# A change to a kernel

A Trainium2 kernel in raw Bass. Each change is traced through the code before it is run; then its result is given, and at the end why.

## The inputs

From the reference program:

~~~python
kernel_name = 'mk_seq_preln_d1_jaxref_r4_d991a8'
_drawn_inputs = setup_inputs
def setup_inputs(seed: int=0):
    np.random.seed(seed)
    _w = jnp.asarray
    def _L0_attn_setup():
        import jax, jax.numpy as jnp
        import numpy as np
        D_MODEL = 256
        N_HEADS = 16
        D_K = D_MODEL // N_HEADS
        THETA = 10000.0
        def _rope(x, pos):
            half = D_K // 2
            inv_freq = THETA ** (-jnp.arange(0, half, dtype=jnp.float32) * 2.0 / D_K)
            ang = pos[:, None].astype(jnp.float32) * inv_freq[None, :]
            cos, sin = (jnp.cos(ang), jnp.sin(ang))
            x1, x2 = (x[..., 0::2], x[..., 1::2])
            r1 = x1 * cos - x2 * sin
            r2 = x1 * sin + x2 * cos
            out = jnp.stack([r1, r2], axis=-1).reshape(x.shape)
            return out
        key = jax.random.key(seed)
        ks = jax.random.split(key, 5)
        b, s = (4, 512)
        sc = 1.0 / np.sqrt(D_MODEL)
        return {'x': jax.random.normal(ks[0], (b, s, D_MODEL), dtype=jnp.float32), 'Wq': jax.random.normal(ks[1], (D_MODEL, D_MODEL), dtype=jnp.float32) * sc, 'Wk': jax.random.normal(ks[2], (D_MODEL, D_MODEL), dtype=jnp.float32) * sc, 'Wv': jax.random.normal(ks[3], (D_MODEL, D_MODEL), dtype=jnp.float32) * sc, 'Wo': jax.random.normal(ks[4], (D_MODEL, D_MODEL), dtype=jnp.float32) * sc}
    _L0_attn_in = _L0_attn_setup()
    def _L0_ffn_setup():
        import jax, jax.numpy as jnp
        import numpy as np
        INT8_MAX = 127.0
        def _absmax_scale(x, axes):
            amax = jnp.max(jnp.abs(x), axis=axes, keepdims=True)
            return jnp.maximum(amax, 1e-12) / INT8_MAX
        key = jax.random.key(seed)
        k1, k2 = jax.random.split(key)
        lhs = jax.random.normal(k1, (4, 2048, 256), dtype=jnp.float32)
        rhs = jax.random.normal(k2, (256, 256), dtype=jnp.float32)
        return {'lhs': lhs, 'rhs': rhs}
    _L0_ffn_in = _L0_ffn_setup()
    _d = {'L0_attn_x': _L0_attn_in['x'], 'L0_attn_Wq': _L0_attn_in['Wq'], 'L0_attn_Wk': _L0_attn_in['Wk'], 'L0_attn_Wv': _L0_attn_in['Wv'], 'L0_attn_Wo': _L0_attn_in['Wo'], 'L0_ffn_rhs': _L0_ffn_in['rhs']}
    _x0 = _d['L0_attn_x']
    _d['L0_attn_x'] = jax.random.normal(jax.random.fold_in(jax.random.key(seed), 1), (8, 1024, 256), dtype=_x0.dtype)
    del _x0
    return _d
def setup_inputs(seed=0):
    import zlib
    import numpy as np
    out = dict(_drawn_inputs(seed))
    spreads = {}
    factors = {}
    for name, (base, spread) in spreads.items():
        noise = np.random.default_rng([zlib.crc32(name.encode()), seed]).standard_normal(out[name].shape)
        drawn = base * np.exp(spread * noise) if base else spread * noise
        out[name] = jnp.asarray(drawn.astype(out[name].dtype))
    for name, factor in factors.items():
        out[name] = (out[name] * factor).astype(out[name].dtype)
    return out
~~~

## The kernel

This version passes the check below. Parts that the changes do not touch are left out, as marked.

~~~python
from contextlib import ExitStack
import numpy as np
import concourse.bass as bass
from concourse import mybir
F32 = mybir.dt.float32
BF16 = mybir.dt.bfloat16
ALU = mybir.AluOpType
ACT = mybir.ActivationFunctionType
AX = mybir.AxisListType
RMAX = bass.bass_isa.ReduceOp.max
P = 128
B, S, D = 8, 1024, 256
HEADS, DK = 16, 16
KH = D // P
SB = S // P
GH = 4
GROUPS = HEADS // GH
HH = P // DK
STACK = 6 * DK
BANK = 512
CHUNKS = S // BANK
EPS = 1e-5
MAGIC = 1.5 * 2.0 ** 23
NEG = -1e38
# ... lines 25 to 33 stand in the diff
DIAGONAL = [n for n, (c, kb) in enumerate(COMBOS) if span(c, kb)[2]]
def max_fills():
    out = []
    for qb in range(SB):
# ... lines 38 to 53 stand in the diff
        return g + 2, range(first, first + FILLS_AT[ci])
# ... lines 55 to 80 stand in the diff
PROLOGUE = [("xt", n) for n in range(4)] + [("qk", n) for n in range(8)] + [("v", n) for n in range(4)]
class Body:
    def __init__(self, b, tail, ahead, used_before):
        self.b, self.tail, self.ahead, self.used_before = b, tail, ahead, used_before
    def side(self, g, ci):
        for kind, n in SIDE.get((g, ci), []):
            if kind in OF_NEXT and not self.ahead or kind in OF_LAST and not self.tail:
                continue
            if kind == "mx" and g == GROUPS - 1 and not self.ahead:
                continue
            yield kind, n
    def order(self):
        return [(g, kind, n) for g in range(GROUPS) for ci in range(NC) for kind, n in self.side(g, ci)]
    def use(self, g, kind, n):
        return self.used_before + self.order().index((g, kind, n))
# ... lines 96 to 101 left out
END_USES = LAST.used_before + len(LAST.order())
def middle(b):
    return Body(b, True, True, PROLOGUE_USES + len(FIRST.order()) + (b - 1) * MID_USES)
def attention_quantised_kernel(nc, x, wqT, wkT, wvT, woT, rhs, cosT, sinT, out):
# ... lines 106 to 108 left out
    q_scratch = nc.dram_tensor("q_scratch", [B, 3, D, S], BF16, kind="Internal").ap()
    k_scratch = nc.dram_tensor("k_scratch", [B, 3, D, S], BF16, kind="Internal").ap()
# ... lines 111 to 113 left out
    with ExitStack() as ctx:
        def sb(name, shape, dt):
            return ctx.enter_context(nc.sbuf_tensor(name, shape, dt))
        def psum(name, shape, dt):
            return ctx.enter_context(nc.psum_tensor(name, shape, dt))
        def sem(name):
            return ctx.enter_context(nc.semaphore(name))
# ... lines 121 to 129 stand in the diff
        ident_b = sb("ident_b", [P, P], BF16)
        mask = sb("mask", [P, GH, P], BF16)
        minus_half = sb("minus_half", [P, SB], F32)
        xt = sb("xt", [P, SB, D], F32)
# ... lines 134 to 138 left out
        raw = [sb(f"raw_{z}", [P, S], F32) for z in "qk"]
        swapped = [sb(f"swapped_{z}", [P, S], F32) for z in "qk"]
        rotated = sb("rotated", [P, BANK], F32)
        parts = [sb(f"parts_{z}", [P, 3, S], BF16) for z in "qk"]
        v_all = sb("v_all", [P, SB, D], F32)
        stack = [[sb(f"stack_{z}{g}", [P, GH, S], BF16) for g in range(GROUPS)] for z in "qk"]
        v_unit = [sb(f"v_unit{n}", [P, SB, GH, 2 * DK], F32) for n in range(2)]
        probs = [sb(f"probs{n}", [P, GH, BANK], F32) for n in range(2)]
        maxima = sb("maxima", [P, 2, SB, GH], F32)
        neg_max = sb("neg_max", [P, SB, GH], F32)
        neg_max_parts = sb("neg_max_parts", [P, SB, GH, 2], BF16)
        max_rows = sb("max_rows", [2 * GH, S], BF16)
# ... lines 151 to 153 left out
        sums = sb("sums", [HH * SB, P], F32)
        recips = sb("recips", [P, S], F32)
        res = sb("res", [P, SB, D], F32)
        stats2 = sb("stats2", [P, 2, 6], F32)
        mean_var2 = sb("mean_var2", [P, 2, 2], F32)
        var_eps2 = sb("var_eps2", [P, 2], F32)
        rstd2 = sb("rstd2", [P, 2], F32)
        xn2 = sb("xn2", [P, 2, D], F32)
# ... lines 162 to 172 stand in the diff
        weights_loaded = sem("weights_loaded")
        tables_loaded = sem("tables_loaded")
        consts_f = sem("consts_f")
        consts_ready = sem("consts_ready")
# ... lines 177 to 191 left out
        max_taken = sem("max_taken")
        neg_max_step = sem("neg_max_step")
        max_rows_placed = sem("max_rows_placed")
        scores_ready = sem("scores_ready")
        exp_done = sem("exp_done")
        diagonal_masked = sem("diagonal_masked")
        values_added = sem("values_added")
# ... lines 199 to 211 left out
        def positive(value):
            return not isinstance(value, int) or value > 0
        block = ctx.enter_context(nc.Block())
        @block.sync
        def _(sp):
            def load_x(n):
                sp.dma_start(xt[:, :, :], x_v[n]).then_inc(x_loaded, 16)
# ... lines 219 to 226 left out
            def load_stack(n, g):
# ... lines 228 to 230 left out
                if positive(GROUPS * (n - 1) + g + 1):
                    sp.wait_ge(scores_ready, STEPS * (GROUPS * (n - 1) + g + 1))
# ... lines 233 to 238 left out
                for i in range(GH):
                    sp.dma_start(stack[0][g][STACK:STACK + 2, i, :], no_max[:, :]).then_inc(stack_loaded[g], 16)
            def move_out(b, g, body=None):
                sp.wait_ge(o_copied, 2 * (GROUPS * b + g + 1))
                sp.sem_inc(passed, 1)
                if body is not None:
                    sp.wait_ge(side_ready, body.use(1, "wo", 3) + 1)
# ... lines 246 to 251 left out
            def load_sums(b, h):
                for n in range(2):
                    sp.wait_ge(o_moved[n], 16 * (GH + 1) * (2 * b + h + 1))
                src = sum_scratch[b, HH * h:HH * (h + 1), :].rearrange("h (n s) -> (h n) s", s=P)
                sp.dma_start(sums[:, :], src).then_inc(sums_loaded, 16)
            def spread_recips(b, h):
                sp.wait_ge(sums_inverted, 2 * b + h + 1)
                dst = rec_scratch[b, HH * h:HH * (h + 1), :].rearrange("h (n s) -> (h n) s", s=P)
                sp.dma_start(dst, sums[:, :]).then_inc(recips_stored, 16)
# ... lines 261 to 268 left out
            def load_residual(n):
                if positive(64 * n):
                    sp.wait_ge(out_stored, 64 * n)
                sp.dma_start(res[:, :, :], x_v[n]).then_inc(res_loaded, 16)
            def store_out(n, j):
                sp.wait_ge(out_ready, 4 * n + j + 1)
                sp.dma_start(out_v[n, :, 2 * j:2 * j + 2, :], res[:, 2 * j:2 * j + 2, :]).then_inc(out_stored, 16)
            def run(body):
# ... lines 277 to 279 left out
                if body.tail:
# ... lines 281 to 286 left out
                    load_residual(b - 1)
                    load_stack(b, 3)
                if body.ahead:
# ... lines 290 to 300 stand in the diff
                if body.ahead:
                    store_parts(b + 1, 0, 1)
# ... lines 303 to 308 stand in the diff
                    swap_pairs(1, 0, body.emptied("qk", 5))
                    swap_pairs(1, 1, body.emptied("qk", 7))
                move_out(b, 2)
            load_x(0)
            for w, src in ((wq, wqT), (wk, wkT), (wv, wvT), (wo, woT), (rhs_f, rhs)):
# ... lines 314 to 317 left out
            for h in range(2):
                for z in range(2):
                    swap_pairs(h, z, PROLOGUE.index(("qk", 4 * h + 2 * z + 1)) + 1)
# ... lines 321 to 332 left out
            for j in range(4):
                store_out(B - 1, j)
            sp.wait_ge(out_stored, 64 * B)
            for z in range(2):
                sp.wait_ge(parts_stored[z], 32 * B)
            for n in range(2):
                sp.wait_ge(o_moved[n], 16 * (GH + 1) * 2 * B)
# ... lines 340 to 359 stand in the diff
                q0, w, diagonal = span(c, kb)
                if ci == 0:
                    pe.wait_ge(v_unit_ready, u + 1)
# ... lines 363 to 369 stand in the diff
                    last = nc.tensor.matmul(o_bank[32 * i:32 * (i + 1), q0 - BANK * c:q0 - BANK * c + w],
                                            v_unit[g % 2][:, kb, i, :], probs[ci % 2][:, i, 0:w],
                                            start=(kb == 0), stop=(kb == 4 * c + 3), skip_group_check=True)
                last.then_inc(values_added, 1)
            def max_scores(b, g, f):
                qb, _, h0, heads, k0, kw, diagonal = FILLS[f]
# ... lines 376 to 384 stand in the diff
                for i in range(heads):
                    last = nc.tensor.matmul(bank[:, i, :], stack[0][g][:, h0 + i, P * qb:P * (qb + 1)],
                                            stack[1][g][:, h0 + i, k0:k0 + kw],
                                            start=not diagonal and i == 0, stop=True, skip_group_check=True)
                last.then_inc(max_scores_ready, 1)
            def side(kind, n, use):
                if positive(use):
                    pe.wait_ge(side_free, use)
                half = side_bank[:, :].rearrange("p (s n) -> p s n", s=2)
                if kind == "xt":
                    for s in range(2):
                        for k in range(KH):
                            last = nc.tensor.transpose(side_bank[:, P * (2 * k + s):P * (2 * k + s + 1)],
                                                       xt[:, 2 * n + s, P * k:P * (k + 1)], ident_f[:, :])
                elif kind == "qk":
                    h, z, c = n // 4, n // 2 % 2, n % 2
                    for k in range(KH):
                        last = nc.tensor.matmul(side_bank[:, :], (wq, wk)[z][:, k, P * h:P * (h + 1)],
                                                xnT[:, k, BANK * c:BANK * (c + 1)], start=(k == 0), stop=(k == KH - 1))
                elif kind == "v":
                    for s in range(2):
                        for k in range(KH):
                            last = nc.tensor.matmul(half[:, s, :], xnT[:, k, P * (2 * n + s):P * (2 * n + s + 1)],
                                                    wv[:, k, :], start=(k == 0), stop=(k == KH - 1))
                elif kind == "mx":
                    for t in range(4):
                        lhs = neg_max_parts[:, 4 * n + t, :, :].rearrange("p h a -> p (h a)")
                        last = nc.tensor.matmul(side_bank[0:2 * GH, P * t:P * (t + 1)], lhs, ident_b[:, :],
                                                start=True, stop=True)
                elif kind == "wo":
                    for s in range(2):
                        for k in range(KH):
                            last = nc.tensor.matmul(half[:, s, :], attn[:, k, P * (2 * n + s):P * (2 * n + s + 1)],
                                                    wo[:, k, :], start=(k == 0), stop=(k == KH - 1))
# ... lines 419 to 425 stand in the diff
                        for k in range(KH):
                            last = nc.tensor.matmul(half[:, s, :], quantT[:, s, k, :], rhs_8[:, k, :],
                                                    start=(k == 0), stop=(k == KH - 1))
                last.then_inc(side_ready, 1)
            def side_wait(kind, n, element, unit):
                if kind == "xt":
                    pe.wait_ge(xn_ready, SB * element + 2 * n + 2)
                elif kind == "mx":
                    pe.wait_ge(neg_max_step, 3 * unit + 3)
                elif kind == "wo":
                    pe.wait_ge(attn_scaled, 2 * (element + 1))
                elif kind == "tq":
                    pe.wait_ge(tail_step, 13 * (4 * element + n + 1))
            def run(body):
                b = body.b
                for g in range(GROUPS):
                    for ci in range(NC):
                        if ci + 1 < NC:
                            nxt = (b, g, ci + 1)
                        elif g + 1 < GROUPS:
                            nxt = (b, g + 1, 0)
                        else:
                            nxt = (b + 1, 0, 0) if body.ahead else None
# ... lines 449 to 470 stand in the diff
            for use, (kind, n) in enumerate(PROLOGUE):
                side_wait(kind, n, 0, 0)
                side(kind, n, use)
            for f in range(NF):
                max_scores(0, 0, f)
            for f in range(EARLY):
                max_scores(0, 1, f)
# ... lines 478 to 485 stand in the diff
            run(LAST)
            for n in range(4):
                for step, kind in enumerate(OF_LAST):
                    side_wait(kind, n, B - 1, 0)
                    side(kind, n, END_USES + 3 * n + step)
        @block.scalar
        def _(act):
# ... lines 493 to 504 stand in the diff
                if positive(NC * u + (NC if c else 4)):
                    act.wait_ge(values_added, NC * u + (NC if c else 4))
                if c == 0:
                    if positive(16 * (GH + 1) * (2 * b + g // 2)):
                        act.wait_ge(o_moved[g % 2], 16 * (GH + 1) * (2 * b + g // 2))
                nc.scalar.activation(o_raw[g % 2][:, BANK * c:BANK * (c + 1)], o_bank[:, :], ACT.Copy)\
                    .then_inc(o_copied, 1)
            def empty(kind, n, use, element, unit):
                act.wait_ge(side_ready, use + 1)
                if kind == "xt":
                    src = side_bank[:, :].rearrange("p (k n) -> p k n", k=KH)
                    nc.scalar.activation(xnT[:, :, 2 * P * n:2 * P * (n + 1)], src, ACT.Copy).then_inc(side_free, 1)
                elif kind == "qk":
                    h, z, c = n // 4, n // 2 % 2, n % 2
                    before = ROPE_HALF * (2 * element + h - 1) + 2 * ROPE_OPS * (z + 1)
                    if not (isinstance(element, int) and element == 0 and h == 0):
                        if positive(before):
                            act.wait_ge(rope_step, before)
                    nc.scalar.activation(raw[z][:, BANK * c:BANK * (c + 1)], side_bank[:, :], ACT.Copy)\
                        .then_inc(side_free, 1)
                elif kind == "v":
                    if positive(GROUPS * element):
                        act.wait_ge(v_unit_ready, GROUPS * element)
                    src = side_bank[:, :].rearrange("p (s n) -> p s n", s=2)
                    nc.scalar.activation(v_all[:, 2 * n:2 * n + 2, :], src, ACT.Copy).then_inc(side_free, 1)
                else:
                    if positive(16 * GH * unit):
                        act.wait_ge(max_rows_placed, 16 * GH * unit)
                    nc.scalar.activation(max_rows[:, BANK * n:BANK * (n + 1)], side_bank[0:2 * GH, :], ACT.Copy)\
                        .then_inc(side_free, 1)
                    if n == 1:
                        act.wait_ge(side_free, use + 1)
                        g = place_group[0]
                        for i in range(GH):
                            act.dma_start(stack[0][g][STACK:STACK + 2, i, :], max_rows[2 * i:2 * i + 2, :])\
                                .then_inc(max_rows_placed, 16)
            place_group = [0]
            def run(body):
                b = body.b
                for g in range(GROUPS):
                    for ci in range(NC):
                        exps(b, g, ci)
                        if ci == 0 and g > 0:
                            copy_o(b, g - 1, 1)
                        elif ci == 0 and body.tail:
                            copy_o(b - 1, GROUPS - 1, 1)
                        if ci == 4:
                            copy_o(b, g, 0)
                        if ci > 0:
                            for kind, n in body.side(g, ci - 1):
                                if kind in BY_SCALAR:
                                    place_group[0] = (g + 1) % GROUPS
                                    empty(kind, n, body.use(g, kind, n), b + 1, GROUPS * b + g + 1)
            for use, (kind, n) in enumerate(PROLOGUE):
                empty(kind, n, use, 0, 0)
            for n in range(2):
                empty("mx", n, len(PROLOGUE) + n, 0, 0)
            run(FIRST)
            with act.Fori(1, B - 1) as b:
                run(middle(b))
# ... lines 565 to 567 left out
        def _(dve):
            def take_max(b, g, f):
                qb, part, h0, heads, _, kw, _ = FILLS[f]
                n = NF * (GROUPS * b + g) + f
                if f == 0:
# ... lines 573 to 579 stand in the diff
                u = GROUPS * b + g
                dve.wait_ge(max_taken, NF * (u + 1))
                nc.vector.tensor_reduce(neg_max[:, :, :], maxima[:, :, :, :].rearrange("p a q h -> p q h a"),
                                        AX.X, ALU.max, negate=True).then_inc(neg_max_step, 1)
                dve.wait_ge(neg_max_step, 3 * u + 1)
                if positive(16 * GH * u):
                    dve.wait_ge(max_rows_placed, 16 * GH * u)
                nc.vector.tensor_copy(neg_max_parts[:, :, :, 0], neg_max[:, :, :]).then_inc(neg_max_step, 1)
                dve.wait_ge(neg_max_step, 3 * u + 2)
                nc.vector.tensor_tensor(neg_max_parts[:, :, :, 1], neg_max[:, :, :], neg_max_parts[:, :, :, 0],
                                        ALU.subtract).then_inc(neg_max_step, 1)
            def statistics(n, k):
                if k == 0:
                    dve.wait_ge(x_loaded, 16 * (n + 1))
                    if positive(17 * n):
                        dve.wait_ge(norm_step, 17 * n)
                    if positive(SB * n):
                        dve.wait_ge(xn_ready, SB * n)
                for s in range(4 * k, 4 * k + 4):
                    nc.vector.bn_stats(stats[:, s, :], xt[:, s, :]).then_inc(norm_step, 1)
                if k == 1:
                    if positive(17 * n + SB):
# ... lines 602 to 605 left out
                    if positive(17 * n + 2 * SB):
# ... lines 607 to 609 left out
            def normalise(n, k):
                dve.wait_ge(rstd_ready, n + 1)
                for s in range(4 * k, 4 * k + 4):
                    nc.vector.tensor_scalar(xt[:, s, :], xt[:, s, :], mean_var[:, s, 0:1], rstd[:, s:s + 1],
                                            ALU.subtract, ALU.mult).then_inc(xn_ready, 1)
            def invert_sums(b, h):
                dve.wait_ge(sums_loaded, 16 * (2 * b + h + 1))
                nc.vector.reciprocal(sums[:, :], sums[:, :]).then_inc(sums_inverted, 1)
            def scale_attn(b, h):
                dve.wait_ge(recips_loaded, 16 * HH * (2 * b + h + 1))
                for n in range(2):
                    dve.wait_ge(o_moved[n], 16 * (GH + 1) * (2 * b + h + 1))
                nc.vector.tensor_tensor(attn[:, h, :], attn[:, h, :], recips[:, :], ALU.mult).then_inc(attn_scaled, 1)
            half = side_bank[:, :].rearrange("p (s n) -> p s n", s=2)
            def add_attention(n, j, use):
                t = 13 * (4 * n + j)
                dve.wait_ge(side_ready, use + 1)
# ... lines 627 to 630 left out
                dve.wait_ge(side_free, use + 1)
                if positive(t):
# ... lines 633 to 641 left out
            def quantise(n, j):
                t = 13 * (4 * n + j)
                dve.wait_ge(rstd2_ready, 4 * n + j + 1)
                for s in range(2):
                    nc.vector.tensor_scalar(xn2[:, s, :], res[:, 2 * j + s, :], mean_var2[:, s, 0:1],
                                            rstd2[:, s:s + 1], ALU.subtract, ALU.mult).then_inc(tail_step, 1)
                dve.wait_ge(tail_step, t + 7)
                nc.vector.tensor_reduce(row_amax[:, :], xn2[:, :, :], AX.X, ALU.max, apply_absolute_value=True)\
                    .then_inc(tail_step, 1)
                dve.wait_ge(tail_step, t + 8)
                nc.vector.tensor_scalar(row_scale[:, j, :], row_amax[:, :], 1e-12, 1.0 / 127.0, ALU.max, ALU.mult)\
                    .then_inc(tail_step, 1)
                dve.wait_ge(tail_step, t + 9)
                nc.vector.reciprocal(row_inv[:, :], row_scale[:, j, :]).then_inc(tail_step, 1)
                dve.wait_ge(tail_step, t + 10)
                for s in range(2):
# ... lines 658 to 664 stand in the diff
                nc.vector.tensor_scalar(quantT[:, :, :, :], side_b16, -127.0, None, ALU.max).then_inc(side_free, 1)
            def finish_rows(n, j, use):
                dve.wait_ge(side_ready, use + 1)
                if positive(4 * n + j):
                    dve.wait_ge(out_ready, 4 * n + j)
                for s in range(2):
                    last = nc.vector.scalar_tensor_tensor(out=ff_out[:, s, :], in0=half[:, s, :],
                                                          scalar=row_scale[:, j, s:s + 1], in1=rhs_scale[:, :],
                                                          op0=ALU.mult, op1=ALU.mult)
                last.then_inc(side_free, 1)
                dve.wait_ge(side_free, use + 1)
                rows = res[:, 2 * j:2 * j + 2, :]
                nc.vector.tensor_tensor(rows, rows, ff_out[:, :, :], ALU.add).then_inc(out_ready, 1)
            def run(body):
                b = body.b
                for g in range(GROUPS):
                    for ci in range(NC):
# ... lines 682 to 688 stand in the diff
                            if kind == "wo":
                                add_attention(b - 1, n, use)
                            elif kind == "tq":
                                copy_quantT(use)
                            elif kind == "ff":
                                finish_rows(b - 1, n, use)
                        for kind, n in VECTOR_SIDE.get((g, ci), []):
# ... lines 696 to 698 left out
                                normalise(b + 1, n)
                            elif kind == "sums" and (n == 0 or body.tail):
                                invert_sums(b - n, n)
                            elif kind == "scale" and (n == 0 or body.tail):
# ... lines 703 to 709 stand in the diff
            nc.vector.memset(maxima[:, 1, 0:4, :], NEG).then_inc(presets_ready, 1)
            nc.vector.memset(no_max[:, :], 0.0).then_inc(presets_ready, 1)
            for g in range(GROUPS):
                nc.vector.memset(stack[0][g][STACK:P, :, :], 0.0).then_inc(presets_ready, 1)
# ... lines 714 to 731 stand in the diff
            dve.wait_ge(rhs_step, 6)
            nc.vector.tensor_scalar(rhs_8[:, :, :], rhs_f[:, :, :], 127.0, -127.0, ALU.min, ALU.max)\
                .then_inc(rhs_step, 1)
            dve.wait_ge(presets_ready, 2 + GROUPS)
            for f in range(NF):
# ... lines 737 to 746 left out
            for n in range(4):
                use = END_USES + 3 * n
                add_attention(B - 1, n, use)
                quantise(B - 1, n)
                copy_quantT(use + 1)
                finish_rows(B - 1, n, use + 2)
        @block.gpsimd
        def _(pool):
            def power(n):
                pool.wait_ge(norm_step, 17 * (n + 1))
                if positive(SB * n):
# ... lines 758 to 763 left out
            def rope(n, h, k):
# ... lines 765 to 769 left out
                if op == 0:
# ... lines 771 to 773 left out
                    args = (r, r, cos_t[:, cols], ALU.mult)
                elif op == 1:
                    args = (w, w, sin_t[:, cols], ALU.mult)
# ... lines 777 to 779 left out
                elif op == 3:
                    if positive(16 * (2 * n + h)):
                        pool.wait_ge(parts_stored[z], 16 * (2 * n + h))
                    args = (parts[z][:, 0, cols], r, w, ALU.add)
                elif op == 4:
                    pool.wait_ge(rope_step, t + 4)
                    args = (r, rotated[:, :], parts[z][:, 0, cols], ALU.subtract)
                elif op == 5:
                    args = (parts[z][:, 1, cols], rotated[:, :], parts[z][:, 0, cols], ALU.subtract)
                else:
                    pool.wait_ge(rope_step, t + 6)
                    args = (parts[z][:, 2, cols], r, parts[z][:, 1, cols], ALU.subtract)
                nc.gpsimd.tensor_tensor(*args).then_inc(rope_step, 1)
            def lay_out_values(b, g, emptied):
                u = GROUPS * b + g
                if emptied is not None:
                    pool.wait_ge(side_free, emptied)
                    pool.sem_inc(passed, 1)
                if positive(NC * (u - 1)):
                    pool.wait_ge(values_added, NC * (u - 1))
                pool.sem_inc(passed, 1)
                src = v_all[:, :, GH * DK * g:GH * DK * (g + 1)].rearrange("p k (h d) -> p k h d", d=DK)
# ... lines 802 to 808 stand in the diff
                                        pattern=[[0, GH], [1, P]], channel_multiplier=-1)\
                    .then_inc(diagonal_masked, 1)
            def run(body):
                b = body.b
                for g in range(GROUPS):
                    k = 0
                    for ci in range(NC):
# ... lines 816 to 823 left out
                        for kind, n in body.side(g, ci):
                            if kind == "wo":
                                power2(b - 1, n)
                        if g in ROPE_AT and body.ahead:
                            for _ in range(ROPE_AT[g][ci]):
# ... lines 829 to 837 left out
            for g in range(GROUPS):
                nc.gpsimd.memset(stack[1][g][STACK:P, :, :], 0.0).then_inc(consts_f, 1)
            pool.wait_ge(consts_f, 6 + GROUPS)
            for g in range(GROUPS):
                nc.gpsimd.memset(stack[1][g][STACK:STACK + 2, :, :], 1.0).then_inc(consts_f, 1)
# ... lines 843 to 847 left out
            nc.gpsimd.affine_select(out=mask[:, :, :], in_=mask[:, :, :], compare_op=ALU.is_ge, fill=NEG, base=0,
                                    pattern=[[0, GH], [-1, P]], channel_multiplier=1).then_inc(consts_f, 1)
            pool.wait_ge(consts_f, 9 + 2 * GROUPS)
# ... lines 851 to 857 stand in the diff
                if h == 0:
                    lay_out_values(0, 0, len(PROLOGUE))
            run(FIRST)
            with pool.Fori(1, B - 1) as b:
# ... lines 862 to 895 left out
~~~

## The check

Each version is built for the chip and then run in the instruction-level simulator with its race detector on. The run must end, and the outputs must be finite and agree with the reference within bounds. A version can fail by a data race, a semaphore race, a deadlock, NaN or inf, wrong values, a read of memory that it has not written, or a refusal by the build. The simulator fills memory that was never written with NaN and refuses most reads of bytes that still belong to an earlier tile.

## Change 1, to the kernel above

~~~diff
--- before.py
+++ after.py
@@ -25,9 +25,11 @@
 THETA = 10000.0
 Q_PARTS = (0, 1, 2, 0, 1, 0)
 K_PARTS = (0, 0, 0, 1, 1, 2)
-COMBOS = [(c, kb) for c in range(CHUNKS) for kb in range(4 * (c + 1))]
+COMBOS = [(0, kb) for kb in range(4)] + [(1, kb) for kb in (0, 4, 1, 5, 2, 6, 3, 7)]
 NC = len(COMBOS)
-STEPS = 2 * NC
+STEPS = GH * NC
+RING = 3
+assert STEPS % RING == 0
 def span(c, kb):
     q0 = max(BANK * c, P * kb)
     return q0, BANK * (c + 1) - q0, P * kb >= BANK * c
@@ -38,16 +40,16 @@
         ranges = [(0, 0, P * (qb + 1))] if qb < 4 else [(0, 0, BANK), (1, BANK, P * (qb + 1) - BANK)]
         for part, k0, kw in ranges:
             per = min(GH, BANK // kw)
-            per = {1: 1, 2: 2, 3: 2, 4: 4}[per] if kw != 3 * P else 1
+            per = 1 if kw >= 3 * P else 2 if kw == 2 * P or qb == 0 else 4
             for h0 in range(0, GH, per):
                 out.append((qb, part, h0, per, k0, kw, k0 + kw == P * (qb + 1)))
     return out
 FILLS = max_fills()
 NF = len(FILLS)
-FILLS_AT = [4, 3, 2, 1, 4, 4, 5, 4, 4, 3, 2, 2]
+FILLS_AT = [4, 3, 2, 1, 4, 4, 5, 3, 4, 2, 5, 2]
 AHEAD = 8
 EARLY = sum(FILLS_AT[AHEAD:])
-assert sum(FILLS_AT) == NF == 38 and len(FILLS_AT) == NC
+assert sum(FILLS_AT) == NF and NF % RING == 0 and len(FILLS_AT) == NC
 def fills_at(g, ci):
     if ci >= AHEAD:
         first = sum(FILLS_AT[AHEAD:ci])
@@ -55,26 +57,25 @@
     first = EARLY + sum(FILLS_AT[:ci])
     return g + 1, range(first, first + FILLS_AT[ci])
 SIDE = {
-    (0, 5): [("xt", 0)], (0, 6): [("xt", 1)], (0, 7): [("xt", 2)], (0, 8): [("mx", 0), ("mx", 1)],
-    (0, 9): [("xt", 3)], (0, 10): [("qk", 0)],
-    (1, 0): [("qk", 1)], (1, 1): [("qk", 2)], (1, 2): [("wo", 0)], (1, 3): [("qk", 3)],
-    (1, 4): [("tq", 0), ("wo", 1)], (1, 5): [("ff", 0)], (1, 6): [("tq", 1), ("wo", 2)],
-    (1, 7): [("ff", 1)], (1, 8): [("mx", 0), ("mx", 1), ("tq", 2)], (1, 9): [("ff", 2), ("wo", 3)],
-    (1, 11): [("tq", 3)],
-    (2, 0): [("ff", 3)], (2, 1): [("qk", 4)], (2, 4): [("qk", 5)], (2, 5): [("qk", 6)], (2, 6): [("qk", 7)],
-    (2, 8): [("mx", 0), ("mx", 1)],
+    (0, 5): [("xt", 0)], (0, 6): [("xt", 1)], (0, 7): [("xt", 2)], (0, 8): [("mx", 0)], (0, 9): [("mx", 1)],
+    (0, 10): [("xt", 3)], (0, 11): [("qk", 0)],
+    (1, 0): [("qk", 1)], (1, 1): [("qk", 2)], (1, 2): [("wo", 0)], (1, 3): [("qk", 3)], (1, 4): [("wo", 1)],
+    (1, 5): [("wo", 2)], (1, 6): [("tq", 0)], (1, 7): [("ff", 0)], (1, 8): [("mx", 0)], (1, 9): [("mx", 1)],
+    (1, 10): [("wo", 3), ("tq", 1)], (1, 11): [("ff", 1)],
+    (2, 0): [("tq", 2)], (2, 1): [("ff", 2)], (2, 2): [("qk", 4)], (2, 3): [("tq", 3)], (2, 4): [("ff", 3)],
+    (2, 5): [("qk", 5)], (2, 6): [("qk", 6)], (2, 7): [("qk", 7)], (2, 8): [("mx", 0)], (2, 9): [("mx", 1)],
     (3, 0): [("v", 0)], (3, 2): [("v", 1)], (3, 4): [("v", 2)], (3, 6): [("v", 3)],
-    (3, 8): [("mx", 0), ("mx", 1)],
+    (3, 8): [("mx", 0)], (3, 9): [("mx", 1)],
 }
 VECTOR_SIDE = {
     (0, 2): [("stats", 0)], (0, 3): [("stats", 1)], (0, 4): [("norm", 0), ("sums", 1)], (0, 5): [("norm", 1)],
     (0, 8): [("scale", 1)],
     (1, 3): [("quant", 0)], (1, 5): [("quant", 1)], (1, 7): [("quant", 2)], (1, 10): [("quant", 3)],
-    (2, 4): [("sums", 0)], (2, 8): [("scale", 0)],
+    (2, 5): [("sums", 0)], (2, 10): [("scale", 0)],
 }
 ROPE_OPS = 7
 ROPE_HALF = 4 * ROPE_OPS
-ROPE_AT = {1: [0, 2, 2, 1, 3, 4, 3, 3, 3, 3, 2, 2], 3: [2, 2, 2, 1, 3, 3, 3, 3, 3, 2, 2, 2]}
+ROPE_AT = {1: [0, 1, 2, 1, 4, 3, 3, 3, 4, 2, 3, 2], 3: [3, 2, 2, 1, 3, 3, 3, 2, 3, 2, 3, 1]}
 assert all(sum(v) == ROPE_HALF for v in ROPE_AT.values())
 BY_SCALAR = ("xt", "qk", "v", "mx")
 OF_NEXT, OF_LAST = ("xt", "qk", "v"), ("wo", "tq", "ff")
@@ -121,9 +122,7 @@
         wq, wk, wv, wo = (sb(f"w{c}", [P, KH, D], F32) for c in "qkvo")
         rhs_f = sb("rhs_f", [P, KH, D], F32)
         rhs_8 = sb("rhs_8", [P, KH, D], BF16)
-        rhs_amax = sb("rhs_amax", [P, D], F32)
         rhs_scale = sb("rhs_scale", [P, D], F32)
-        rhs_inv = sb("rhs_inv", [P, D], F32)
         cos_t = sb("cos_t", [P, S], F32)
         sin_t = sb("sin_t", [P, S], F32)
         ident_f = sb("ident_f", [P, P], F32)
@@ -162,11 +161,12 @@
         row_amax = sb("row_amax", [P, 2], F32)
         row_scale = sb("row_scale", [P, 4, 2], F32)
         row_inv = sb("row_inv", [P, 2], F32)
-        quant_8 = sb("quant_8", [P, 2, D], BF16)
+        quant_8 = [sb(f"quant_8_{n}", [P, 2, D], BF16) for n in range(2)]
         quantT = sb("quantT", [P, 2, KH, P], BF16)
         ff_out = sb("ff_out", [P, 2, D], F32)
-        scores = [psum(f"scores{n}", [P, 2, BANK], F32) for n in range(2)]
-        max_bank = [psum(f"max_bank{n}", [P, BANK], F32) for n in range(2)]
+        rhs_amax, rhs_inv = ff_out[:, 0, :], ff_out[:, 1, :]
+        scores = [psum(f"scores{n}", [P, BANK], F32) for n in range(RING)]
+        max_bank = [psum(f"max_bank{n}", [P, BANK], F32) for n in range(RING)]
         o_bank = psum("o_bank", [P, BANK], F32)
         side_bank = psum("side_bank", [P, BANK], F32)
         side_b16 = side_bank[:, 0:BANK // 2].bitcast(BF16).rearrange("p (s k n) -> p s k n", s=2, k=KH)
@@ -290,11 +290,10 @@
                     swap_pairs(0, 0, body.emptied("qk", 1))
                     swap_pairs(0, 1, body.emptied("qk", 3))
                 if body.tail:
-                    for j in range(3):
-                        store_out(b - 1, j)
+                    store_out(b - 1, 0)
                 move_out(b, 0, body if body.tail else None)
                 if body.tail:
-                    store_out(b - 1, 3)
+                    store_out(b - 1, 1)
                 if body.ahead:
                     store_parts(b + 1, 0, 0)
                 move_out(b, 1)
@@ -303,6 +302,9 @@
                 load_sums(b, 0)
                 if body.ahead:
                     load_stack(b + 1, 0)
+                if body.tail:
+                    store_out(b - 1, 2)
+                    store_out(b - 1, 3)
                 spread_recips(b, 0)
                 if body.ahead:
                     load_stack(b + 1, 1)
@@ -340,20 +342,17 @@
             sp.wait_ge(recips_stored, 32 * B)
         @block.tensor
         def _(pe):
-            def score_pair(b, g, ci, pair):
+            def key_scores(b, g, ci, i):
                 u = GROUPS * b + g
-                step = STEPS * u + 2 * ci + pair
-                if ci == 0 and pair == 0:
+                step = GH * ci + i
+                if step == 0:
                     pe.wait_ge(max_rows_placed, 16 * GH * (u + 1))
-                if positive(step - 1):
-                    pe.wait_ge(exp_done, step - 1)
+                if positive(STEPS * u + step - RING + 1):
+                    pe.wait_ge(exp_done, STEPS * u + step - RING + 1)
                 q0, w, _ = span(*COMBOS[ci])
                 kb = COMBOS[ci][1]
-                for j in range(2):
-                    i = 2 * pair + j
-                    last = nc.tensor.matmul(scores[pair][:, j, 0:w], stack[1][g][:, i, P * kb:P * (kb + 1)],
-                                            stack[0][g][:, i, q0:q0 + w], start=True, stop=True)
-                last.then_inc(scores_ready, 1)
+                nc.tensor.matmul(scores[step % RING][:, 0:w], stack[1][g][:, i, P * kb:P * (kb + 1)],
+                                 stack[0][g][:, i, q0:q0 + w], start=True, stop=True).then_inc(scores_ready, 1)
             def values(b, g, ci):
                 u = GROUPS * b + g
                 c, kb = COMBOS[ci]
@@ -363,7 +362,7 @@
                 if kb == 0:
                     if positive(2 * u + c):
                         pe.wait_ge(o_copied, 2 * u + c)
-                pe.wait_ge(exp_done, STEPS * u + 2 * ci + 2)
+                pe.wait_ge(exp_done, STEPS * u + GH * (ci + 1))
                 if diagonal:
                     pe.wait_ge(diagonal_masked, len(DIAGONAL) * u + DIAGONAL.index(ci) + 1)
                 for i in range(GH):
@@ -376,9 +375,9 @@
                 n = NF * (GROUPS * b + g) + f
                 if f == 0:
                     pe.wait_ge(stack_loaded[g], 16 * 16 * (b + 1))
-                if positive(n - 1):
-                    pe.wait_ge(max_taken, n - 1)
-                bank = max_bank[f % 2][:, 0:heads * kw].rearrange("p (h k) -> p h k", h=heads)
+                if positive(n - RING + 1):
+                    pe.wait_ge(max_taken, n - RING + 1)
+                bank = max_bank[f % RING][:, 0:heads * kw].rearrange("p (h k) -> p h k", h=heads)
                 if diagonal:
                     nc.tensor.matmul(bank[:, :, kw - P:kw], ident_b[:, :], mask[:, 0:heads, :],
                                      start=True, stop=False, skip_group_check=True)
@@ -419,7 +418,7 @@
                 elif kind == "tq":
                     for s in range(2):
                         for k in range(KH):
-                            last = nc.tensor.transpose(side_b16[:, s, k, :], quant_8[:, s, P * k:P * (k + 1)],
+                            last = nc.tensor.transpose(side_b16[:, s, k, :], quant_8[n % 2][:, s, P * k:P * (k + 1)],
                                                        ident_b[:, :])
                 else:
                     for s in range(2):
@@ -449,22 +448,18 @@
                         gf, fills = fills_at(g, ci)
                         fills = list(fills) if gf < GROUPS or body.ahead else []
                         bf, gf = (b, gf) if gf < GROUPS else (b + 1, gf - GROUPS)
-                        if nxt is not None:
-                            score_pair(*nxt, 0)
-                        for f in fills[0:1]:
-                            max_scores(bf, gf, f)
-                        if nxt is not None:
-                            score_pair(*nxt, 1)
-                        for f in fills[1:2]:
-                            max_scores(bf, gf, f)
-                        for kind, n in body.side(g, ci):
-                            element = b + 1 if kind in OF_NEXT else b - 1
-                            side_wait(kind, n, element, GROUPS * b + g + 1)
-                            side(kind, n, body.use(g, kind, n))
-                        for f in fills[2:3]:
-                            max_scores(bf, gf, f)
+                        for i in range(GH):
+                            if nxt is not None:
+                                key_scores(*nxt, i)
+                            if i == GH - 1:
+                                for kind, n in body.side(g, ci):
+                                    element = b + 1 if kind in OF_NEXT else b - 1
+                                    side_wait(kind, n, element, GROUPS * b + g + 1)
+                                    side(kind, n, body.use(g, kind, n))
+                            for f in fills[i:i + 1]:
+                                max_scores(bf, gf, f)
                         values(b, g, ci)
-                        for f in fills[3:]:
+                        for f in fills[GH:]:
                             max_scores(bf, gf, f)
             pe.wait_ge(consts_ready, 1)
             pe.wait_ge(weights_loaded, 16 * 5)
@@ -478,8 +473,8 @@
             for n in range(2):
                 side_wait("mx", n, 0, 0)
                 side("mx", n, len(PROLOGUE) + n)
-            score_pair(0, 0, 0, 0)
-            score_pair(0, 0, 0, 1)
+            for i in range(GH):
+                key_scores(0, 0, 0, i)
             run(FIRST)
             with pe.Fori(1, B - 1) as b:
                 run(middle(b))
@@ -493,12 +488,12 @@
             def exps(b, g, ci):
                 u = GROUPS * b + g
                 _, w, _ = span(*COMBOS[ci])
-                for pair in range(2):
-                    act.wait_ge(scores_ready, STEPS * u + 2 * ci + pair + 1)
-                    if pair == 0:
-                        if positive(NC * u + ci - 1):
-                            act.wait_ge(values_added, NC * u + ci - 1)
-                    nc.scalar.activation(probs[ci % 2][:, 2 * pair:2 * pair + 2, 0:w], scores[pair][:, :, 0:w],
+                for i in range(GH):
+                    step = GH * ci + i
+                    act.wait_ge(scores_ready, STEPS * u + step + 1)
+                    if i == 0 and positive(NC * u + ci - 1):
+                        act.wait_ge(values_added, NC * u + ci - 1)
+                    nc.scalar.activation(probs[ci % 2][:, i, 0:w], scores[step % RING][:, 0:w],
                                          ACT.Exp, scale=float(DK) ** -0.5).then_inc(exp_done, 1)
             def copy_o(b, g, c):
                 u = GROUPS * b + g
@@ -573,7 +568,7 @@
                     if positive(3 * (GROUPS * b + g)):
                         dve.wait_ge(neg_max_step, 3 * (GROUPS * b + g))
                 dve.wait_ge(max_scores_ready, n + 1)
-                bank = max_bank[f % 2][:, 0:heads * kw].rearrange("p (h k) -> p h k", h=heads)
+                bank = max_bank[f % RING][:, 0:heads * kw].rearrange("p (h k) -> p h k", h=heads)
                 nc.vector.tensor_reduce(maxima[:, part, qb, h0:h0 + heads], bank, AX.X, ALU.max)\
                     .then_inc(max_taken, 1)
             def negate_max(b, g):
@@ -658,7 +653,7 @@
                     nc.vector.tensor_scalar(xn2[:, s, :], xn2[:, s, :], row_inv[:, s:s + 1], MAGIC,
                                             ALU.mult, ALU.add).then_inc(tail_step, 1)
                 dve.wait_ge(tail_step, t + 12)
-                nc.vector.tensor_scalar(quant_8[:, :, :], xn2[:, :, :], MAGIC, 127.0, ALU.subtract, ALU.min)\
+                nc.vector.tensor_scalar(quant_8[j % 2][:, :, :], xn2[:, :, :], MAGIC, 127.0, ALU.subtract, ALU.min)\
                     .then_inc(tail_step, 1)
             def copy_quantT(use):
                 dve.wait_ge(side_ready, use + 1)
@@ -682,7 +677,7 @@
                         gf, fills = fills_at(g, ci)
                         fills = list(fills) if gf < GROUPS or body.ahead else []
                         bf, gf = (b, gf) if gf < GROUPS else (b + 1, gf - GROUPS)
-                        for f in fills[:2]:
+                        for f in fills[:GH - 1]:
                             take_max(bf, gf, f)
                         for kind, n in body.side(g, ci):
                             use = body.use(g, kind, n)
@@ -703,7 +698,7 @@
                                 scale_attn(b - n, n)
                             elif kind == "quant" and body.tail:
                                 quantise(b - 1, n)
-                        for f in fills[2:]:
+                        for f in fills[GH - 1:]:
                             take_max(bf, gf, f)
                         if ci == AHEAD - 1 and fills:
                             negate_max(bf, gf)
@@ -714,18 +709,18 @@
             statistics(0, 0)
             statistics(0, 1)
             dve.wait_ge(weights_loaded, 16 * 5)
-            nc.vector.tensor_reduce(rhs_amax[:, :], rhs_f[:, :, :].rearrange("p k n -> p n k"), AX.X, ALU.max,
+            nc.vector.tensor_reduce(rhs_amax, rhs_f[:, :, :].rearrange("p k n -> p n k"), AX.X, ALU.max,
                                     apply_absolute_value=True).then_inc(rhs_step, 1)
             normalise(0, 0)
             normalise(0, 1)
             dve.wait_ge(rhs_reduced, 1)
-            nc.vector.tensor_scalar(rhs_scale[:, :], rhs_inv[:, :], 1e-12, 1.0 / 127.0, ALU.max, ALU.mult)\
+            nc.vector.tensor_scalar(rhs_scale[:, :], rhs_inv, 1e-12, 1.0 / 127.0, ALU.max, ALU.mult)\
                 .then_inc(rhs_step, 1)
             dve.wait_ge(rhs_step, 2)
-            nc.vector.reciprocal(rhs_amax[:, :], rhs_scale[:, :]).then_inc(rhs_step, 1)
+            nc.vector.reciprocal(rhs_amax, rhs_scale[:, :]).then_inc(rhs_step, 1)
             dve.wait_ge(rhs_step, 3)
             for k in range(KH):
-                nc.vector.tensor_tensor(rhs_f[:, k, :], rhs_f[:, k, :], rhs_amax[:, :], ALU.mult).then_inc(rhs_step, 1)
+                nc.vector.tensor_tensor(rhs_f[:, k, :], rhs_f[:, k, :], rhs_amax, ALU.mult).then_inc(rhs_step, 1)
             dve.wait_ge(rhs_step, 5)
             nc.vector.tensor_scalar(rhs_f[:, :, :], rhs_f[:, :, :], MAGIC, MAGIC, ALU.add, ALU.subtract)\
                 .then_inc(rhs_step, 1)
@@ -802,7 +797,7 @@
                 nc.gpsimd.tensor_copy(v_unit[g % 2][:, :, :, 0:DK], src).then_inc(v_unit_ready, 1)
             def mask_diagonal(b, g, ci):
                 u = GROUPS * b + g
-                pool.wait_ge(exp_done, STEPS * u + 2 * ci + 2)
+                pool.wait_ge(exp_done, STEPS * u + GH * (ci + 1))
                 pool.sem_inc(passed, 1)
                 block_ = probs[ci % 2][:, :, 0:P]
                 nc.gpsimd.affine_select(out=block_, in_=block_, compare_op=ALU.is_ge, fill=zero, base=0,
@@ -851,7 +846,7 @@
             nc.gpsimd.sem_inc(consts_ready, 1)
             power(0)
             pool.wait_ge(rhs_step, 1)
-            nc.gpsimd.partition_all_reduce(rhs_inv[:, :], rhs_amax[:, :], P, RMAX).then_inc(rhs_reduced, 1)
+            nc.gpsimd.partition_all_reduce(rhs_inv, rhs_amax, P, RMAX).then_inc(rhs_reduced, 1)
             for h in range(2):
                 for k in range(ROPE_HALF):
                     rope(0, h, k)
~~~

### Trace

1. Hunks in diff order.
- `COMBOS` interleaves chunk 1; `STEPS` becomes 48; `RING = 3`.
- `max_fills` splits differently; `FILLS_AT` changes.
- `SIDE`, `VECTOR_SIDE` and `ROPE_AT` are rescheduled (`side_bank`, `side_ready`, `side_free`).
- `rhs_amax` and `rhs_inv` become views of `ff_out`; `quant_8` becomes two tensors; `scores` and `max_bank` become three one-bank PSUM tensors each.
- SP's `store_out` calls move.
- `score_pair` becomes `key_scores`, one head per step; `values`, `max_scores`, `tq` and PE's `run` follow.
- ACT's `exps` works per head; DVE's `take_max` splits and `quantise` follow; the rhs preparation uses the views; the pool's mask wait becomes `GH * (ci + 1)`.

2. Build-time counts. In `max_fills`, qb 0 to 3 give 2, 2, 4, 4 = 12. For qb 4 to 7, part 0 gives 16 and part 1 gives 1, 2, 4, 4 = 11. NF = 39. `FILLS_AT` sums 4+3+2+1+4+4+5+3+4+2+5+2 = 39, and 39 % 3 = 0. STEPS = 48, divisible by 3. `ROPE_AT[1]` sums to 0+1+2+1+4+3+3+3+4+2+3+2 = 28, and `ROPE_AT[3]` to 3+2+2+1+3+3+3+2+3+2+3+1 = 28. All the asserts hold.

3. PSUM: 3 + 3 + `o_bank` + `side_bank` = 8 banks of 2 KiB. The Trainium skill's PSUM page gives 8 banks per partition, so this fits exactly. In SBUF, `quant_8` gains 1 KiB per partition and the two removed tensors free 2 KiB. No space refusal arises.

4. Does the scores ring overwrite an unread bank? `key_scores` step s waits `exp_done` for 48u + s − 2, which covers step s−3, the previous user of bank s % 3. For s = 3 the wait is 1, met by head 0's exponential. At s = 47 it is 45, covering step 44, whose bank 44 % 3 = 2 equals 47 % 3. The ring is ordered.

5. Does that wait block PE against ACT? At trip ci, head 3 of ci+1 needs head 0 of `exps(ci+1)`. That exponential waits `values_added` for NC·u + ci, meaning values through ci−1, which precede this trip on PE. ACT's emptying of `side(g, ci - 1)` in its trip ci comes before `exps(ci+1)`, and its `side_ready` was given in PE's trip ci−1. No cycle there.

6. The max ring: fill n waits `max_taken` at n − 2, hence fill n−3 has been reduced; n and f agree modulo 3 because NF is a multiple of 3. DVE takes fills in the same sequence: f 13 to 38 of one group, then 0 to 12 of the following one (EARLY = 4+2+5+2 = 13). A diagonal fill's mask matmul has `start=True` and its score matmuls have `start=False`, so the masked columns accumulate and the others overwrite.

7. Output accumulation under the new `COMBOS`: chunk 1 starts at ci = 4 with kb 0 (`start`) and ends at ci = 11 with kb 7 (`stop`). `copy_o(b, g, 0)` at ci = 4 waits for 4 values, and PE's kb == 0 wait on `o_copied` guards the bank. `DIAGONAL` becomes 0, 1, 2, 3, 5, 7, 9, 11, still 8 long. The pool's caller is among lines left out, so its count is not traced.

8. The rhs views: `rhs_amax` is written by the reduce before the pool reads it behind `rhs_step` 1; `rhs_inv` is written by the pool before DVE reads it behind `rhs_reduced`. `ff_out` is first written by `finish_rows`, which needs a tail body, later on the same DVE queue after the rhs waits. No early clash.

9. The side schedule: does every side that PE issues get emptied? ACT's lines are unchanged: `if ci > 0:` then `for kind, n in body.side(g, ci - 1):` with `ci` in `range(NC)`. With NC = 12 the slots reached are 0 to 10. Slot 11 of a group is never visited, and the next group's ci = 0 visits none. Previously the only slot-11 entry was `(1, 11): [("tq", 3)]`, emptied by DVE, which reads `body.side(g, ci)` directly. The new table has `(0, 11): [("qk", 0)]`, and "qk" is in `BY_SCALAR`.

10. Could another instruction empty it? DVE's run dispatches "wo", "tq" and "ff" only. The pool's and SP's printed lines only wait on `side_free`. After ACT's loop over ci the printed code goes straight to the prologue loop, with no marked omission. No slot-11 `empty` exists.

11. By hand in `run(FIRST)`, b = 0, `ahead` true, `tail` false. The prologue uses 16 sides plus 2 "mx", giving uses 0 to 17. Group 0 then gives xt0 = 18, xt1 = 19, xt2 = 20, mx0 = 21, mx1 = 22, xt3 = 23, and qk0 = 24 at ci = 11. ACT empties xt3 in its ci = 11 trip, so `side_free` reaches 24. PE passes `pe.wait_ge(side_free, use)` at 24, runs qk0, and `side_ready` becomes 25.

12. In group 1, ci = 0, PE issues its four `key_scores` and then side qk1, use 25: it waits `side_free` ≥ 25, while the value is 24. ACT runs `exps(0, 1, 0)` and `copy_o(0, 0, 1)`, then `exps(0, 1, 1)`, whose scores were issued before the blocked side and whose `values_added` need is 12, already met. It then calls `empty("qk", 1, ...)`, waiting `side_ready` ≥ 26, while the value is 25. Each needs the other to move first. No later PE or ACT instruction is reachable, so this is permanent.

13. Does the hang depend on `PROLOGUE_USES`, whose line is left out? Only the absolute numbers do; the missing increment between consecutive uses remains, since `order()` includes the slot-11 entry for PE.

14. Remaining places: `quant_8[n % 2]` on PE matches `quant_8[j % 2]` on DVE, and the moved `store_out` calls belong to tail bodies. Both lie in bodies after FIRST, which never finishes.

15. Weighing: the PSUM rings, the accumulation order and the aliases close in the printed lines. The stranded `("qk", 0)` at `(0, 11)` is met on every schedule in the first body, before any tail work. No earlier race or illegal operand was found. The forecast is a deadlock between PE on `side_free` and ACT on `side_ready`.

Verdict before the run: it deadlocks (chance of passing: 3 in 100).

### Result

The version deadlocked.

~~~text
DeadlockException: Deadlock detected!
simulate(): machine quiescent with 35 timeline(s) still parked — deadlock:
  core 0 I-10184: parked on SemWait { wait: SyncWait { sync_type: semaphore, id: 113, ant_name: Some("q_swapped"), wait_mode: sem_ge_imm, wait_value: Some(96), wait_reg: None }, receive_overhead_ns: 8 }
  core 0 I-1417: parked on SemWait { wait: SyncWait { sync_type: semaphore, id: 112, ant_name: Some("side_free"), wait_mode: sem_ge_imm, wait_value: Some(25), wait_reg: None }, receive_overhead_ns: 29 }
  core 0 I-167: parked on SemWait { wait: SyncWait { sync_type: semaphore, id: 112, ant_name: Some("side_free"), wait_mode: sem_ge_imm, wait_value: Some(26), wait_reg: None }, receive_overhead_ns: 0 }
  core 0 I-5891: parked on SemWait { wait: SyncWait { sync_type: semaphore, id: 111, ant_name: Some("side_ready"), wait_mode: sem_ge_imm, wait_value: Some(26), wait_reg: None }, receive_overhead_ns: 4 }
[cut]
~~~

## Trying a fix

Steps 9 to 12: `side_free` 25 and `side_ready` 26 are the blocked `qk` sides, though the cut message names no engines. The repair empties `("qk", 0)` in a visited slot. Likely same slip: `add_attention(2)` waits for `quantise(1)`, scheduled later in slot `(1, 5)`; move it earlier.

~~~diff
--- before.py
+++ after.py
@@ -59,5 +59,5 @@
 SIDE = {
     (0, 5): [("xt", 0)], (0, 6): [("xt", 1)], (0, 7): [("xt", 2)], (0, 8): [("mx", 0)], (0, 9): [("mx", 1)],
-    (0, 10): [("xt", 3)], (0, 11): [("qk", 0)],
+    (0, 10): [("xt", 3), ("qk", 0)],
     (1, 0): [("qk", 1)], (1, 1): [("qk", 2)], (1, 2): [("wo", 0)], (1, 3): [("qk", 3)], (1, 4): [("wo", 1)],
     (1, 5): [("wo", 2)], (1, 6): [("tq", 0)], (1, 7): [("ff", 0)], (1, 8): [("mx", 0)], (1, 9): [("mx", 1)],
@@ -71,5 +71,5 @@
     (0, 2): [("stats", 0)], (0, 3): [("stats", 1)], (0, 4): [("norm", 0), ("sums", 1)], (0, 5): [("norm", 1)],
     (0, 8): [("scale", 1)],
-    (1, 3): [("quant", 0)], (1, 5): [("quant", 1)], (1, 7): [("quant", 2)], (1, 10): [("quant", 3)],
+    (1, 3): [("quant", 0)], (1, 4): [("quant", 1)], (1, 7): [("quant", 2)], (1, 10): [("quant", 3)],
     (2, 5): [("sums", 0)], (2, 10): [("scale", 0)],
 }
~~~

ACT empties `xt` 3 and then `qk` 0 in its trip 11; its scores precede both sides on PE, so the pair drains, and every use number stays. `quantise(1)` now follows `add_attention(1)` in trip 4 and precedes `add_attention(2)`, keeping thirteen `tail_step` counts per block in order. The risk is the left-out waits of DVE, the pool and SP in tail bodies, which the first deadlock kept from running. Chance of passing: 77 in 100.

The patched version passed the check.

The run confirms the patched version in the simulator (not run on a chip). The slot move cures the fault: ACT now visits every side that it must empty, and no wait is added or loosened. It gives up the separate slots of `("xt", 3)` and `("qk", 0)`. The `quant` move guessed at left-out lines of `add_attention`, and no run tested it alone. It does not answer the same slip: DVE does visit slot `(1, 5)`, and the question there is the order of two entries on one engine. ACT's loop still skips slot 11 for any later entry.

## Why change 1 failed

Every side use needs one emptier, in the order of the uses. The rule comes from the code: PE's `side` and the readers of `side_bank` count the same uses. Before the change, the only slot-11 entry was `("tq", 3)`, which DVE empties from `body.side(g, ci)`, so ACT's lag of one trip did no harm. A chip would likely hang too, since no printed line makes the missing increment (not run).

The trace in hindsight. The forecast before the first run was right, and steps 9 to 12 decided it. One sentence of step 10 is false as written: it says that SP's printed lines only wait on `side_free`, but the printed SP wait on a side semaphore is `sp.wait_ge(side_ready, body.use(1, "wo", 3) + 1)`, and the body of `swap_pairs` is left out. It is still a wait and not an increment, so the conclusion stands. Step 7 left the pool's mask order to omitted lines. Step 14 did not trace the tail bodies, which the first run never completed; there `("wo", 2)` and `("quant", 1)` shared slot `(1, 5)`, with the `wo` side first on DVE. The patched version ran those bodies with `("quant", 1)` moved, so it does not show whether the shared slot was a fault.

To carry over. When work is moved between slots of a shared schedule table, check that the loop of each engine that must act on that work visits the new slot, above all the last one where a consumer lags by one trip and skips its first.
